# Attention stage: earlier placement of the row-maximum transposes, their negation, the output transpose and the projection among the score and exponential work

A Trainium2 kernel in raw Bass, reviewed for correctness before it was run.

## The reference

~~~python
import numpy as np
import jax
import jax.numpy as jnp
def _softmax(x, axis=-1):
    return jax.nn.softmax(x, axis=axis)
def _gelu(x):
    return jax.nn.gelu(x, approximate=True)
def _silu(x):
    return jax.nn.silu(x)
def _sigmoid(x):
    return jax.nn.sigmoid(x)
def _layernorm(x, axis=-1, eps=1e-05):
    m = jnp.mean(x, axis=axis, keepdims=True)
    v = jnp.var(x, axis=axis, keepdims=True)
    return (x - m) / jnp.sqrt(v + eps)
def _scatter_add(tgt, idx, src, axis=0):
    return tgt.at[idx].add(src)
def _segment_sum(src, seg, n):
    return jax.ops.segment_sum(src, seg, n)
kernel_name = 'mk_prb_d2_jaxref_r8_b1ba3b'
def setup_inputs(seed: int=0):
    np.random.seed(seed)
    _w = jnp.asarray
    def _L0_attn_setup():
        import jax, jax.numpy as jnp
        import numpy as np
        B, N, F, H = (2, 256, 128, 16)
        HD = F // H
        SQRT_D = float(np.sqrt(F))
        key = jax.random.key(seed)
        ks = jax.random.split(key, 9)
        s = 1.0 / np.sqrt(F)
        mk = lambda k: jax.random.uniform(k, (F, F), jnp.float32, -s, s)
        mb = lambda k: jax.random.uniform(k, (F,), jnp.float32, -s, s)
        return {'x': jax.random.normal(ks[0], (B, N, F), jnp.float32), 'Wq': mk(ks[1]), 'bq': mb(ks[2]), 'Wk': mk(ks[3]), 'bk': mb(ks[4]), 'Wv': mk(ks[5]), 'bv': mb(ks[6]), 'Wo': mk(ks[7]), 'bo': mb(ks[8])}
    _L0_attn_in = _L0_attn_setup()
    def _L0_ffn_setup():
        import jax, jax.numpy as jnp
        import numpy as np
        E = 8
        K = 2
        key = jax.random.key(seed)
        ks = jax.random.split(key, 6)
        B, S, D, F = (4, 256, 128, 512)
        s_d = 1.0 / np.sqrt(D).astype(np.float32)
        s_f = 1.0 / np.sqrt(F).astype(np.float32)
        return {'x': jax.random.normal(ks[0], (B, S, D), jnp.float32), 'ln_w': jnp.ones((D,), jnp.float32), 'Wg': jax.random.normal(ks[1], (D, E), jnp.float32) * s_d, 'bg': jnp.zeros((E,), jnp.float32), 'W1a': jax.random.normal(ks[2], (E, D, F), jnp.float32) * s_d, 'b1a': jnp.zeros((E, F), jnp.float32), 'W1b': jax.random.normal(ks[3], (E, D, F), jnp.float32) * s_d, 'b1b': jnp.zeros((E, F), jnp.float32), 'W2': jax.random.normal(ks[4], (E, F, D), jnp.float32) * s_f, 'b2': jnp.zeros((E, D), jnp.float32)}
    _L0_ffn_in = _L0_ffn_setup()
    def _L1_attn_setup():
        import jax, jax.numpy as jnp
        import numpy as np
        D_MODEL = 128
        N_HEADS = 16
        D_LATENT = 32
        HEAD_DIM = D_MODEL // N_HEADS
        def apply_rope(x):
            B, T, H, D = x.shape
            inv_freq = 1.0 / 10000.0 ** (jnp.arange(0, D, 2, dtype=jnp.float32) / D)
            t = jnp.arange(T, dtype=jnp.float32)
            freqs = t[:, None] * inv_freq[None, :]
            sin_f = jnp.sin(freqs)[None, :, None, :]
            cos_f = jnp.cos(freqs)[None, :, None, :]
            x1, x2 = jnp.split(x, 2, axis=-1)
            return jnp.concatenate([x1 * cos_f - x2 * sin_f, x1 * sin_f + x2 * cos_f], axis=-1)
        key = jax.random.key(seed)
        ks = jax.random.split(key, 10)
        B, T = (4, 512)
        s = lambda fan_in: 1.0 / np.sqrt(fan_in)
        return {'x': jax.random.normal(ks[0], (B, T, D_MODEL), dtype=jnp.float32), 'Wq': jax.random.normal(ks[1], (D_MODEL, D_MODEL), dtype=jnp.float32) * s(D_MODEL), 'bq': jnp.zeros((D_MODEL,), jnp.float32), 'Wdown': jax.random.normal(ks[2], (D_MODEL, D_LATENT), dtype=jnp.float32) * s(D_MODEL), 'bdown': jnp.zeros((D_LATENT,), jnp.float32), 'Wup': jax.random.normal(ks[3], (D_LATENT, 2 * D_MODEL), dtype=jnp.float32) * s(D_LATENT), 'bup': jnp.zeros((2 * D_MODEL,), jnp.float32), 'Wout': jax.random.normal(ks[4], (D_MODEL, D_MODEL), dtype=jnp.float32) * s(D_MODEL), 'bout': jnp.zeros((D_MODEL,), jnp.float32)}
    _L1_attn_in = _L1_attn_setup()
    def _L1_ffn_setup():
        import jax, jax.numpy as jnp
        import numpy as np
        BLOCK = 16
        _GRID = jnp.array([0.0, 0.5, 1.0, 1.5, 2.0, 3.0, 4.0, 6.0], dtype=jnp.float32)
        _MID = jnp.array([0.25, 0.75, 1.25, 1.75, 2.5, 3.5, 5.0], dtype=jnp.float32)
        def fp4_quant_dequant(x):
            shape = x.shape
            xb = x.reshape(shape[:-1] + (shape[-1] // BLOCK, BLOCK))
            scale = jnp.max(jnp.abs(xb), axis=-1, keepdims=True) / 6.0
            scale = jnp.maximum(scale, jnp.float32(1e-12))
            xn = xb / scale
            idx = jnp.searchsorted(_MID, jnp.abs(xn))
            q = _GRID[idx] * jnp.sign(xn) * scale
            return q.reshape(shape)
        def fp4_linear(x, w):
            xq = fp4_quant_dequant(x)
            wq = fp4_quant_dequant(w)
            return jnp.einsum('bsk,nk->bsn', xq, wq)
        key = jax.random.key(seed)
        k1, k2, k3, k4 = jax.random.split(key, 4)
        H, I = (128, 352)
        x = jax.random.normal(k1, (4, 512, H), dtype=jnp.float32)
        w_gate = jax.random.normal(k2, (I, H), dtype=jnp.float32) * 0.02
        w_up = jax.random.normal(k3, (I, H), dtype=jnp.float32) * 0.02
        w_down = jax.random.normal(k4, (H, I), dtype=jnp.float32) * 0.02
        return {'x': x, 'w_gate': w_gate, 'w_up': w_up, 'w_down': w_down}
    _L1_ffn_in = _L1_ffn_setup()
    _d = {'L0_attn_x': _L0_attn_in['x'], 'L0_attn_Wq': _L0_attn_in['Wq'], 'L0_attn_bq': _L0_attn_in['bq'], 'L0_attn_Wk': _L0_attn_in['Wk'], 'L0_attn_bk': _L0_attn_in['bk'], 'L0_attn_Wv': _L0_attn_in['Wv'], 'L0_attn_bv': _L0_attn_in['bv'], 'L0_attn_Wo': _L0_attn_in['Wo'], 'L0_attn_bo': _L0_attn_in['bo'], 'L0_ffn_ln_w': _L0_ffn_in['ln_w'], 'L0_ffn_Wg': _L0_ffn_in['Wg'], 'L0_ffn_bg': _L0_ffn_in['bg'], 'L0_ffn_W1a': _L0_ffn_in['W1a'], 'L0_ffn_b1a': _L0_ffn_in['b1a'], 'L0_ffn_W1b': _L0_ffn_in['W1b'], 'L0_ffn_b1b': _L0_ffn_in['b1b'], 'L0_ffn_W2': _L0_ffn_in['W2'], 'L0_ffn_b2': _L0_ffn_in['b2'], 'L1_attn_Wq': _L1_attn_in['Wq'], 'L1_attn_bq': _L1_attn_in['bq'], 'L1_attn_Wdown': _L1_attn_in['Wdown'], 'L1_attn_bdown': _L1_attn_in['bdown'], 'L1_attn_Wup': _L1_attn_in['Wup'], 'L1_attn_bup': _L1_attn_in['bup'], 'L1_attn_Wout': _L1_attn_in['Wout'], 'L1_attn_bout': _L1_attn_in['bout'], 'L1_ffn_w_gate': _L1_ffn_in['w_gate'], 'L1_ffn_w_up': _L1_ffn_in['w_up'], 'L1_ffn_w_down': _L1_ffn_in['w_down']}
    _x0 = _d['L0_attn_x']
    _d['L0_attn_x'] = jax.random.normal(jax.random.fold_in(jax.random.key(seed), 1), (8, 512, 128), dtype=_x0.dtype)
    del _x0
    return _d
def reference(L0_attn_x, L0_attn_Wq, L0_attn_bq, L0_attn_Wk, L0_attn_bk, L0_attn_Wv, L0_attn_bv, L0_attn_Wo, L0_attn_bo, L0_ffn_ln_w, L0_ffn_Wg, L0_ffn_bg, L0_ffn_W1a, L0_ffn_b1a, L0_ffn_W1b, L0_ffn_b1b, L0_ffn_W2, L0_ffn_b2, L1_attn_Wq, L1_attn_bq, L1_attn_Wdown, L1_attn_bdown, L1_attn_Wup, L1_attn_bup, L1_attn_Wout, L1_attn_bout, L1_ffn_w_gate, L1_ffn_w_up, L1_ffn_w_down):
    def _L0_attn_ref(x, Wq, bq, Wk, bk, Wv, bv, Wo, bo):
        import jax, jax.numpy as jnp
        import numpy as np
        B, N, F, H = (2, 256, 128, 16)
        HD = F // H
        SQRT_D = float(np.sqrt(F))
        b, n, f = x.shape
        q = (x @ Wq.T + bq).reshape(b, n, H, HD)
        k = (x @ Wk.T + bk).reshape(b, n, H, HD)
        v = (x @ Wv.T + bv).reshape(b, n, H, HD)
        score = jnp.einsum('bihd,bjhd->bhij', q, k)
        attn = jax.nn.softmax(score / SQRT_D, axis=-1)
        o = jnp.einsum('bhij,bjhd->bihd', attn, v).reshape(b, n, f)
        return o @ Wo.T + bo
    def _L0_ffn_ref(x, ln_w, Wg, bg, W1a, b1a, W1b, b1b, W2, b2):
        import jax, jax.numpy as jnp
        import numpy as np
        E = 8
        K = 2
        B, S, D = x.shape
        eps = jnp.finfo(x.dtype).eps
        xn = x * jax.lax.rsqrt(jnp.mean(x * x, axis=-1, keepdims=True) + eps) * ln_w
        logits = xn @ Wg + bg
        vals, idx = jax.lax.top_k(logits, K)
        topk_w = jax.nn.softmax(vals, axis=-1)
        we = jnp.sum(jax.nn.one_hot(idx, E, dtype=x.dtype) * topk_w[..., None], axis=-2)
        T = B * S
        xf = xn.reshape(T, D)
        wef = we.reshape(T, E).T
        def step(acc, params):
            W1a_e, b1a_e, W1b_e, b1b_e, W2_e, b2_e, w_e = params
            a = xf @ W1a_e + b1a_e
            b = xf @ W1b_e + b1b_e
            y = jax.nn.silu(a) * b @ W2_e + b2_e
            return (acc + w_e[:, None] * y, None)
        out0 = jnp.zeros_like(xf)
        out, _ = jax.lax.scan(step, out0, (W1a, b1a, W1b, b1b, W2, b2, wef))
        return out.reshape(B, S, D)
    def _L1_attn_ref(x, Wq, bq, Wdown, bdown, Wup, bup, Wout, bout):
        import jax, jax.numpy as jnp
        import numpy as np
        D_MODEL = 128
        N_HEADS = 16
        D_LATENT = 32
        HEAD_DIM = D_MODEL // N_HEADS
        def apply_rope(x):
            B, T, H, D = x.shape
            inv_freq = 1.0 / 10000.0 ** (jnp.arange(0, D, 2, dtype=jnp.float32) / D)
            t = jnp.arange(T, dtype=jnp.float32)
            freqs = t[:, None] * inv_freq[None, :]
            sin_f = jnp.sin(freqs)[None, :, None, :]
            cos_f = jnp.cos(freqs)[None, :, None, :]
            x1, x2 = jnp.split(x, 2, axis=-1)
            return jnp.concatenate([x1 * cos_f - x2 * sin_f, x1 * sin_f + x2 * cos_f], axis=-1)
        B, T, D = x.shape
        H, Dh = (N_HEADS, HEAD_DIM)
        q = x @ Wq + bq
        kv_latent = x @ Wdown + bdown
        kv = kv_latent @ Wup + bup
        q = q.reshape(B, T, H, Dh)
        kv = kv.reshape(B, T, H, 2 * Dh)
        k, v = jnp.split(kv, 2, axis=-1)
        q = apply_rope(q)
        k = apply_rope(k)
        att = jnp.einsum('bthd,btgd->bthg', q, k) / jnp.sqrt(jnp.float32(Dh))
        att = jax.nn.softmax(att, axis=-1)
        out = jnp.einsum('bthg,btgd->bthd', att, v)
        out = out.reshape(B, T, D)
        return out @ Wout + bout
    def _L1_ffn_ref(x, w_gate, w_up, w_down):
        import jax, jax.numpy as jnp
        import numpy as np
        BLOCK = 16
        _GRID = jnp.array([0.0, 0.5, 1.0, 1.5, 2.0, 3.0, 4.0, 6.0], dtype=jnp.float32)
        _MID = jnp.array([0.25, 0.75, 1.25, 1.75, 2.5, 3.5, 5.0], dtype=jnp.float32)
        def fp4_quant_dequant(x):
            shape = x.shape
            xb = x.reshape(shape[:-1] + (shape[-1] // BLOCK, BLOCK))
            scale = jnp.max(jnp.abs(xb), axis=-1, keepdims=True) / 6.0
            scale = jnp.maximum(scale, jnp.float32(1e-12))
            xn = xb / scale
            idx = jnp.searchsorted(_MID, jnp.abs(xn))
            q = _GRID[idx] * jnp.sign(xn) * scale
            return q.reshape(shape)
        def fp4_linear(x, w):
            xq = fp4_quant_dequant(x)
            wq = fp4_quant_dequant(w)
            return jnp.einsum('bsk,nk->bsn', xq, wq)
        gate = fp4_linear(x, w_gate)
        y = fp4_linear(x, w_up)
        h = jax.nn.silu(gate) * y
        return fp4_linear(h, w_down)
    x = L0_attn_x
    xn = _layernorm(x, axis=-1)
    x = x + _L0_attn_ref(xn, L0_attn_Wq, L0_attn_bq, L0_attn_Wk, L0_attn_bk, L0_attn_Wv, L0_attn_bv, L0_attn_Wo, L0_attn_bo) + _L0_ffn_ref(xn, L0_ffn_ln_w, L0_ffn_Wg, L0_ffn_bg, L0_ffn_W1a, L0_ffn_b1a, L0_ffn_W1b, L0_ffn_b1b, L0_ffn_W2, L0_ffn_b2)
    xn = _layernorm(x, axis=-1)
    x = x + _L1_attn_ref(xn, L1_attn_Wq, L1_attn_bq, L1_attn_Wdown, L1_attn_bdown, L1_attn_Wup, L1_attn_bup, L1_attn_Wout, L1_attn_bout) + _L1_ffn_ref(xn, L1_ffn_w_gate, L1_ffn_w_up, L1_ffn_w_down)
    return x
_drawn_inputs = setup_inputs
def setup_inputs(seed=0):
    import zlib
    import numpy as np
    out = dict(_drawn_inputs(seed))
    spreads = {'L0_ffn_ln_w': (1.0, 0.2),
     'L0_ffn_bg': (0.0, 0.1),
     'L0_ffn_b1a': (0.0, 0.1),
     'L0_ffn_b1b': (0.0, 0.1),
     'L0_ffn_b2': (0.0, 0.1),
     'L1_attn_bq': (0.0, 0.993),
     'L1_attn_bdown': (0.0, 0.677),
     'L1_attn_bup': (0.0, 0.605),
     'L1_attn_bout': (0.0, 0.281)}
    factors = {'L0_attn_Wq': 8.0,
     'L0_attn_bq': 8.0,
     'L0_attn_Wk': 8.0,
     'L0_attn_bk': 64.0,
     'L0_attn_Wv': 4.151,
     'L1_ffn_w_gate': 6.669,
     'L1_ffn_w_up': 6.528,
     'L1_ffn_w_down': 6.538}
    for name, (base, spread) in spreads.items():
        noise = np.random.default_rng([zlib.crc32(name.encode()), seed]).standard_normal(out[name].shape)
        drawn = base * np.exp(spread * noise) if base else spread * noise
        out[name] = jnp.asarray(drawn.astype(out[name].dtype))
    for name, factor in factors.items():
        out[name] = (out[name] * factor).astype(out[name].dtype)
    return out
~~~

## The kernel before

This version passed the check below.

Parts that the change does not touch are left out, as marked.

~~~python
from contextlib import ExitStack, contextmanager
import concourse.bass as bass
from concourse import mybir
FP32, BF16, FP32R, I32 = mybir.dt.float32, mybir.dt.bfloat16, mybir.dt.float32r, mybir.dt.int32
ACT, ALU, AX = mybir.ActivationFunctionType, mybir.AluOpType, mybir.AxisListType
B, T, F, H, D = 8, 512, 128, 16, 8
P = 128
TT = T // P
NT = B * TT
TOK = B * T
E, FF = 8, 512
FT = FF // P
LAT = 32
I = 352
IT = [(0, 128), (128, 128), (256, 96)]
BLK = 16
G, J = 4, 4
SLOTS = 6
KROWS = SLOTS * D
MROWS = 3
VW = 41
RMS_EPS = 1.1920928955078125e-07
HALF_ULP = 1.0 - 2.0 ** -23
# ... lines 24 to 46 left out
def build(nc, a, out):
# ... lines 48 to 73 left out
    with ctx:
        def sb(name, shape, dt=FP32, stack=ctx):
            return stack.enter_context(nc.sbuf_tensor(name, shape, dt))
        @contextmanager
        def stage():
            numbers = []
            with ExitStack() as stack:
                def sem(name):
                    handle = stack.enter_context(nc.semaphore(name))
# ... lines 83 to 95 left out
        def dram(name, shape, dt):
            return nc.dram_tensor(name, shape, dt, kind="Internal").ap()
# ... lines 98 to 100 left out
        WT = sb("WT", [P, 9, P])
        unit_col = sb("unit_col", [P, 1])
        ps = ctx.enter_context(nc.psum_tensor("ps", [P, 8, 512], FP32))
# ... lines 104 to 126 left out
        def prep(v_all, xf_hi, xf_lo, lg, QZ, KS, VA, s_qk):
            with stage() as (st, sem):
# ... lines 129 to 156 left out
                WRITES = 16 * 4
                with nc.Block() as block:
# ... lines 159 to 243 left out
                    def _(dve):
# ... lines 245 to 251 left out
                        def norm(c, p, first=False, late=False):
                            if not first:
                                dve.wait_ge(s_xn, c)
                            nc.vector.tensor_tensor(xc[:, :, :], x_tok[:, span(c, TT), :],
# ... lines 256 to 341 left out
        def attention(v_all, lg, QZ, KS, VA, s_qk, raw0, bias, s_raw, scale):
            with stage() as (st, sem):
                def t(name, shape, dt=FP32):
                    return sb(f"{name}_a", shape, dt, st)
                PR = t("PR", [P, 2, J, T])
                OA = t("OA", [P, 2, T])
# ... lines 348 to 359 left out
                NW = 9 * F // BLK
# ... lines 361 to 379 left out
                QK_LOADS, M_LOADS = 16 * 18, 16 * MROWS
                SM, AVB, MISC = 3, 5, 7
                FULL_ORDER = ["m0", "TB", "m4", "OT", "WO", "m8", "TA", "m12"]
                FIRST_ORDER = ["m0", "m4", "m8", "TA", "m12"]
                def misc(name, b, edge):
                    if edge == 0:
                        return 1 + FIRST_ORDER.index(name)
                    if edge == B:
                        return 6 + 8 * (B - 1) - 1 + ["TB", "OT", "WO"].index(name)
                    return (b - 1) * 8 + 6 + FULL_ORDER.index(name)
                def prev(edge):
                    return None if edge is None else edge - 1
                def prev_m(b, edge, g):
                    if edge == 0 and g == 0:
                        return 0
                    if g == 0:
                        return (b - 1) * 8 + 5
                    return misc(f"m{4 * (g - 1)}", b, edge)
                assert 1 + FIRST_ORDER.index("m12") == 5
                with nc.Block() as block:
# ... lines 400 to 426 left out
                                    load_qk(sp, QZ, KS, s_qk, b + 1, 1 - p, (g,))
                        pipelined(sp, B, 2, 1, 1, step)
                        load_expert(sp, [raw0], bias, s_raw, 0, 0)
                        sp.wait_ge(s_wes, 1)
                        for hf in range(2):
                            sp.dma_start(wscr[:, hf * 16:(hf + 1) * 16, :].rearrange("e i p -> i e p"),
                                         weT[:, hf, :]).then_inc(s_wsc, 16)
                        sp.wait_ge(s_wsc, 32)
                    @block.gpsimd
                    def _(pool):
                        def values(b, p, waits):
                            if waits:
                                pool.wait_ge(s_av, (b - 1) * 16)
                            copy_by_one(VA[:, p, :, 9:17],
                                                  v_all[:, span(b, TT), :].rearrange("p i (h d) -> p (i h) d", d=D)
                                                  ).then_inc(s_v, 1)
                        def split(x, xp, turn_x, first):
                            pool.wait_ge(s_nm, x + 1)
                            if not first:
                                pool.wait_ge(s_mrow[xp], turn_x * M_LOADS)
                            copy_by_one(mrow[:, xp, 0, :], nm[:, xp, :]).then_inc(s_m1, 1)
                            pool.wait_ge(s_m1, x + 1)
                            nc.gpsimd.tensor_tensor(nr[:, xp, 0, :], nm[:, xp, :], mrow[:, xp, 0, :], ALU.subtract).then_inc(s_m2, 1)
                            pool.wait_ge(s_m2, x + 1)
                            copy_by_one(mrow[:, xp, 1, :], nr[:, xp, 0, :]).then_inc(s_m3, 1)
                            pool.wait_ge(s_m3, x + 1)
                            nc.gpsimd.tensor_tensor(mrow[:, xp, 2, :], nr[:, xp, 0, :], mrow[:, xp, 1, :], ALU.subtract).then_inc(s_m4, 1)
                        nc.gpsimd.memset(w[:, :, :], 0.0).then_inc(s_wfr, 1)
                        values(0, 0, False)
                        split(0, 0, 0, True)
                        def step(b, p, turn, edge):
                            for g in range(G):
                                if edge == B - 1 and g == G - 1:
                                    break
                                split(b * 4 + (g + 1), (g + 1) % 2, b * 2 + (g + 1) // 2, edge == 0 and g == 0)
                                if g == 0 and edge != B - 1:
                                    values(b + 1, 1 - p, edge != 0)
                        pipelined(pool, B, 2, 1, 1, step)
                        pool.wait_ge(s_wsh, 1)
                        nc.gpsimd.tensor_tensor(wv[:, :, :], wq[:, :, :], wt[:, :, :], ALU.subtract).then_inc(s_wr, 1)
                        pool.wait_ge(s_wr, 1)
                        nc.gpsimd.tensor_tensor(wq[:, :, :], wv[:, :, :], wsc[:, :].unsqueeze(2).to_broadcast([P, NW, BLK]),
                                                ALU.mult).then_inc(s_wq, 1)
                    @block.scalar
                    def _(act):
                        def exps(b, p, edge, u, which):
                            if not (edge == 0 and u < 2):
                                act.wait_ge(s_av, b * 16 + (u - 1))
                            for j in which:
                                pos = 4 * u + j
                                act.wait_ge(s_sc, b * 64 + (pos + 1))
                                nc.scalar.activation(PR[:, u % 2, j, :], ps[:, pos % 3, :], ACT.Exp, scale=scale).then_inc(s_pr, 1)
                        def neg_max(x, xp, use, waits):
                            act.wait_ge(s_full, use + 1)
                            if waits:
                                act.wait_ge(s_m4, x - 1)
                            nc.scalar.mul(nm[:, xp, :], ps[0:16, MISC, 0:P], -1.0).then_inc(s_nm, 1)
                            act.wait_ge(s_nm, x + 1)
                            act.sem_inc(s_free, 1)
                        def evacuate(b, half, edge):
                            act.wait_ge(s_av, b * 16 + 8 * (half + 1))
                            if edge != 0:
                                if half == 0:
                                    act.wait_ge(s_full, (misc("TA", b - 1, prev(edge)) if edge != 1 else misc("TA", 0, 0)) + 1)
                                else:
                                    act.wait_ge(s_full, misc("TA", b, edge) + 1)
                            nc.scalar.copy(OA[:, half, :], ps[:, AVB + half, :]).then_inc(s_oa, 1)
                        def out_T(b, use):
                            act.wait_ge(s_full, use + 1)
                            nc.scalar.copy(oT[:, :], ps[:, MISC, :]).then_inc(s_oT, 1)
                            act.wait_ge(s_oT, b + 1)
                            act.sem_inc(s_free, 1)
                        neg_max(0, 0, 0, False)
                        def step(b, p, turn, edge):
                            for u in range(16):
                                exps(b, p, edge, u, range(1))
                                if u % 4 == 1 and not (edge == B - 1 and u == 13):
                                    g = u // 4
                                    neg_max(b * 4 + (g + 1), (g + 1) % 2, misc(f"m{u - 1}", b, edge),
                                            not (edge == 0 and g == 0))
                                exps(b, p, edge, u, range(1, J))
                                if u == 0 and edge != 0:
                                    evacuate(b - 1, 1, prev(edge))
                                if u == 6 and edge != 0:
                                    out_T(b - 1, misc("OT", b, edge))
                                if u == 8:
                                    evacuate(b, 0, edge)
                                if u == 13 and edge == B - 1:
                                    act.wait_ge(s_gap, 1)
                                    nc.scalar.activation(ew[:, 6, :], ew[:, 5, :], ACT.Exp).then_inc(s_gexp, 1)
                        pipelined(act, B, 2, 1, 1, step)
                        evacuate(B - 1, 1, B - 1)
                        act.wait_ge(s_wet, 1)
                        nc.scalar.copy(weT[:, :, :], ps[:, SM, 0:2 * P].rearrange("p (a b) -> p a b", a=2)).then_inc(s_wes, 1)
                        out_T(B - 1, misc("OT", B, B))
                        for k, n in ((0, 4), (4, 4), (8, 1)):
                            act.wait_ge(s_wtr, k // 4 + 1)
                            nc.scalar.copy(WT[:, k:k + n, :], ps[:, k // 4, 0:n * P].rearrange("p (a b) -> p a b", b=P)).then_inc(s_wT, 1)
                    @block.vector
                    def _(dve):
                        def maxima(b, edge, g, u, which):
                            x = b * 4 + (g + 2)
                            for i in which:
                                n = x * 16 + (4 * u + i)
                                col = (u // 2) * 8 + (i % 2) * 4 + 2 * (u % 2) + i // 2
                                dve.wait_ge(s_mxp, n + 1)
                                nc.vector.reduce_max(mx[:, g % 2, col:col + 1], ps[:, SM + i % 2, :], AX.X).then_inc(s_mxr, 1)
                        def rows():
                            return ps[:, MISC, :].rearrange("p (a r) -> p a r", r=32)[:, :, 0:18].rearrange("p a (g e) -> p a g e", g=2)
                        def invert(b, half, use):
                            dve.wait_ge(s_full, use + 1)
                            nc.vector.reciprocal(rden[:, :, :], rows()[:, :, :, 8]).then_inc(s_rd, 1)
                        def normalise(b, half):
                            dve.wait_ge(s_rd, b * 2 + (half + 1))
                            dst = otok[:, :, :].rearrange("p i (j g d) -> p (i j) g d", g=G, d=D)[:, :, 2 * half:2 * half + 2, :]
                            nc.vector.tensor_tensor(dst, rows()[:, :, :, 0:8], rden[:, :, :].unsqueeze(3).to_broadcast([P, 16, 2, D]),
                                                    ALU.mult).then_inc(s_on, 1)
                        def release(b, half):
                            dve.wait_ge(s_on, b * 2 + (half + 1))
                            dve.sem_inc(s_free, 1)
                        def result(b, use):
                            dve.wait_ge(s_full, use + 1)
                            nc.vector.tensor_scalar(accT[:, span(b, T)], ps[:, MISC, :], bo[:, 0:1], None,
                                                    ALU.add).then_inc(s_free, 1)
                        def router():
                            link = Chain(dve, s_gate)
                            rows = [P, NT, E]
                            def over(ap):
                                return ap.unsqueeze(2).to_broadcast(rows)
                            def first_of_largest(src, top, idx, onehot):
                                link(nc.vector.tensor_reduce(top, src[:, :, :], AX.X, ALU.max))
                                link(nc.vector.tensor_tensor(ga[:, :, :], src[:, :, :], over(top), ALU.is_equal))
                                link(nc.vector.scalar_tensor_tensor(ga[:, :, :], ga[:, :, :], -float(E),
                                                                    iota[:, :].unsqueeze(1).to_broadcast(rows), ALU.mult, ALU.add))
                                link(nc.vector.tensor_reduce(idx, ga[:, :, :], AX.X, ALU.min))
                                link(nc.vector.tensor_tensor(onehot[:, :, :], ga[:, :, :], over(idx), ALU.is_equal))
                            first_of_largest(lg, ew[:, 0, :], ew[:, 1, :], oh1)
                            link(nc.vector.scalar_tensor_tensor(gb[:, :, :], oh1[:, :, :], -3e38, lg[:, :, :], ALU.mult, ALU.add))
                            first_of_largest(gb, ew[:, 2, :], ew[:, 4, :], oh2)
                            nc.vector.tensor_tensor(ew[:, 5, :], ew[:, 2, :], ew[:, 0, :], ALU.subtract).then_inc(s_gap, 1)
                            dve.wait_ge(s_gexp, 1)
                            link(nc.vector.tensor_scalar(ew[:, 7, :], ew[:, 6, :], 1.0, None, ALU.add))
                            link(nc.vector.reciprocal(ew[:, 3, :], ew[:, 7, :]))
                            link(nc.vector.tensor_tensor(ew[:, 4, :], ew[:, 6, :], ew[:, 3, :], ALU.mult))
                            link(nc.vector.tensor_tensor(oh1[:, :, :], oh1[:, :, :], over(ew[:, 3, :]), ALU.mult))
                            link(nc.vector.tensor_tensor(oh2[:, :, :], oh2[:, :, :], over(ew[:, 4, :]), ALU.mult))
                            nc.vector.tensor_tensor(ga[:, :, :], oh1[:, :, :], oh2[:, :, :], ALU.add).then_inc(s_we, 1)
                        dve.wait_ge(s_w, 48)
                        for g in (-2, -1):
                            for u in range(4):
                                maxima(0, 0, g, u, range(4))
                        def step(b, p, turn, edge):
                            for u in range(16):
                                g = u // 4
                                if not (edge == B - 1 and g >= 2):
                                    if u % 4 == 0:
                                        dve.wait_ge(s_full, prev_m(b, edge, g) + 1)
                                for i in range(4):
                                    if not (edge == B - 1 and g >= 2):
                                        maxima(b, edge, g, u % 4, [i])
                                    if u == 8 and edge != 0 and i == 0:
                                        result(b - 1, misc("WO", b, edge))
                                    if u == 11 or u == 3 and edge != 0:
                                        of, half, use = (b, 0, "TA") if u == 11 else (b - 1, 1, "TB")
                                        if i == 0:
                                            invert(of, half, misc(use, b, edge))
                                        if i == 1:
                                            normalise(of, half)
                                        if i == 2:
                                            release(of, half)
                                if u == 9 and edge == B - 1:
                                    router()
                                if u == 12 and edge == B - 1:
                                    dve.wait_ge(s_mw, 16 * 7)
                                    dve.wait_ge(s_v, B)
                                    shifted(dve, s_wc, 0, w[:, :, :], wab[:, :], wsc[:, :], wrec[:, :], wv[:, :, :], wa[:, :, :],
                                            wt[:, :, :], wq[:, :, :], NW, s_wsh)
                        pipelined(dve, B, 2, 1, 1, step)
                        invert(B - 1, 1, misc("TB", B, B))
                        normalise(B - 1, 1)
                        release(B - 1, 1)
                        result(B - 1, misc("WO", B, B))
                    @block.tensor
                    def _(pe):
                        def heads(p, hp, slot, rows):
                            return QZ[0:rows, p, slot, hp, :], KS[0:rows, p, slot, :]
                        def max_products(b, p, turn, edge, g, u, which):
                            over, g2 = (g + 2) // 4, (g + 2) % 4
                            if g2 == 0 and u == 0 and 0 in which:
                                pe.wait_ge(s_qk[p ^ over], (turn(over) + 1) * QK_LOADS)
                            for i in which:
                                hp, pl, qt = i % 2, u // 2, 2 * (u % 2) + i // 2
                                k = 16 * (g + 2) + 4 * u + i
                                if not (edge == 0 and k < 2):
                                    pe.wait_ge(s_mxr, b * 64 + (k - 1))
                                q, kk = heads(p ^ over, hp, 2 * g2 + pl, 2 * KROWS)
                                nc.tensor.matmul(ps[:, SM + hp, :], q[:, qt * P:(qt + 1) * P], kk, start=True, stop=True
                                                 ).then_inc(s_mxp, 1)
                        def transpose_max(x_min1, g, use):
                            pe.wait_ge(s_mxr, (x_min1 + 2) * 16)
                            if g >= 0:
                                pe.wait_ge(s_free, use)
                            nc.tensor.transpose(ps[0:16, MISC, 0:P], mx[:, (g + 1) % 2, :], ident[:, :]).then_inc(s_full, 1)
                        def scores(b, p, first, u, which):
                            g, kt = u // 4, u % 4
                            if kt == 0 and 0 in which:
                                pe.wait_ge(s_mrow[g % 2], (b * 2 + (g // 2 + 1)) * M_LOADS)
                            for j in which:
                                pos = 4 * u + j
                                if pos >= 3:
                                    pe.wait_ge(s_pr, b * 64 + (pos - 2))
                                elif not first:
                                    pe.wait_ge(s_pr, (b - 1) * 64 + {0: 64, 1: 62, 2: 63}[pos])
                                q, k = heads(p, j % 2, 2 * g + j // 2, 2 * KROWS + MROWS)
                                nc.tensor.matmul(ps[:, pos % 3, :], k[:, kt * P:(kt + 1) * P], q, start=True, stop=True
                                                 ).then_inc(s_sc, 1)
                        def apply_values(b, p, edge, u):
                            g, kt = u // 4, u % 4
                            if u == 0:
                                pe.wait_ge(s_v, b + 1)
                            if u % 8 == 0 and edge != 0:
                                pe.wait_ge(s_oa, (b - 1) * 2 + (u // 8 + 1))
                            pe.wait_ge(s_pr, b * 64 + 4 * (u + 1))
                            at = 9 if g % 2 == 0 else 0
                            for j in range(J):
                                last = nc.tensor.matmul(ps[32 * j:32 * j + 32, AVB + g // 2, :],
                                                        VA[:, p, kt * H + 4 * j + g, at:at + 32], PR[:, u % 2, j, :],
                                                        start=(g % 2 == 0 and kt == 0), stop=(g % 2 == 1 and kt == 3))
                            last.then_inc(s_av, 1)
                        def transpose_out(b, half, use):
                            pe.wait_ge(s_oa, b * 2 + (half + 1))
                            pe.wait_ge(s_free, use)
                            for i in range(TT):
                                last = nc.tensor.transpose(ps[:, MISC, i * P:(i + 1) * P], OA[:, half, i * P:(i + 1) * P], ident[:, :])
                            last.then_inc(s_full, 1)
                        def transpose_normalised(b, use):
                            pe.wait_ge(s_on, b * 2 + 2)
                            pe.wait_ge(s_free, use)
                            for i in range(TT):
                                last = nc.tensor.transpose(ps[:, MISC, i * P:(i + 1) * P], otok[:, i, :], ident[:, :])
                            last.then_inc(s_full, 1)
                        def project(b, use):
                            pe.wait_ge(s_oT, b + 1)
                            pe.wait_ge(s_free, use)
                            nc.tensor.matmul(ps[:, MISC, :], wo[:, :], oT[:, :], start=True, stop=True).then_inc(s_full, 1)
                        pe.wait_ge(s_w, 48)
                        for u in range(4):
                            max_products(0, 0, lambda o=0: 0, 0, -2, u, range(4))
                        transpose_max(-1, -1, 0)
                        for u in range(4):
                            max_products(0, 0, lambda o=0: 0, 0, -1, u, range(4))
                        scores(0, 0, True, 0, range(J))
                        def step(b, p, turn, edge):
                            for u in range(16):
                                g = u // 4
                                for n in range(4):
                                    if n == 3:
                                        apply_values(b, p, edge, u)
                                    if not (edge == B - 1 and g >= 2):
                                        max_products(b, p, turn, edge, g, u % 4, [n])
                                    if u < 15:
                                        scores(b, p, edge == 0, u + 1, [n])
                                    elif edge != B - 1:
                                        scores(b + 1, 1 - p, False, 0, [n])
                                if u % 4 == 0 and not (edge == B - 1 and u == 12):
                                    transpose_max(b * 4 + g, g, misc(f"m{u}", b, edge))
                                if u == 2 and edge != 0:
                                    transpose_out(b - 1, 1, misc("TB", b, edge))
                                if u == 5 and edge != 0:
                                    transpose_normalised(b - 1, misc("OT", b, edge))
                                if u == 7 and edge != 0:
                                    project(b - 1, misc("WO", b, edge))
                                if u == 10:
                                    transpose_out(b, 0, misc("TA", b, edge))
                        pipelined(pe, B, 2, 1, 1, step)
                        transpose_out(B - 1, 1, misc("TB", B, B))
                        pe.wait_ge(s_we, 1)
                        rows = ga[:, :, :].rearrange("p i e -> p (i e)")
                        for hf in range(2):
                            last = nc.tensor.transpose(ps[:, SM, hf * P:(hf + 1) * P], rows[:, hf * P:(hf + 1) * P], ident[:, :])
                        last.then_inc(s_wet, 1)
                        transpose_normalised(B - 1, misc("OT", B, B))
                        project(B - 1, misc("WO", B, B))
                        pe.wait_ge(s_wq, 1)
                        flat = wq[:, :, :].rearrange("p a b -> p (a b)")
                        for k in range(9):
                            tr = nc.tensor.transpose(ps[:, k // 4, k % 4 * P:(k % 4 + 1) * P], flat[:, k * P:(k + 1) * P], ident[:, :])
                            if k in (3, 7, 8):
                                tr.then_inc(s_wtr, 1)
        def load_expert(eng, raw, bias, s_raw, e, p):
            for n, name in enumerate(("W1a", "W1b")):
                eng.dma_start(raw[p][:, n, :], a[name][bass.ds(e, 1)].rearrange("e d f -> d (e f)")).then_inc(s_raw[p], 16)
            eng.dma_start(raw[p][:, 2, :].rearrange("p (t d) -> p t d", d=F),
                          a["W2"][bass.ds(e, 1)].rearrange("e (t p) d -> p (e t) d", p=P)).then_inc(s_raw[p], 16)
            eng.dma_start(bias[:, p, :], a["b1"][bass.ds(e, 1)].rearrange("e p c -> p (e c)")).then_inc(s_raw[p], 16)
        def experts(xf_hi, xf_lo, raw0, bias, s_raw):
            START = 8
            with stage() as (st, sem):
                def t(name, shape, dt=FP32):
                    return sb(f"{name}_e", shape, dt, st)
                raw = [raw0, t("raw1", [P, 3, FF])]
                w_hi = [t(f"w_hi{p}", [P, 3, FF], FP32R) for p in range(2)]
                w_lo = [t(f"w_lo{p}", [P, 3, FF], FP32R) for p in range(2)]
                weB = t("weB", [P, 2, TOK])
                act_a = t("act_a", [P, 2, T])
                h32 = t("h32", [P, 2, T])
                h_hi, h_lo = t("h_hi", [P, 4, T], FP32R), t("h_lo", [P, 4, T], FP32R)
                y = t("y", [P, 2, T])
                y_w = t("y_w", [P, 2, T])
                s_we = [sem(f"router_weights_loaded{p}") for p in range(2)]
                s_whi, s_wlo = sem("weights_high_ready"), sem("weights_low_ready")
                s_a, s_b, s_s, s_h = sem("a_product"), sem("b_product"), sem("silu_ready"), sem("hidden_ready")
                s_hi, s_lo, s_w2 = sem("hidden_high_ready"), sem("hidden_low_ready"), sem("w2_product")
                s_y, s_yt, s_ye = sem("y_evacuated"), sem("y_weighted"), sem("y_added")
                LOADS = 16 * 4
                A_BANK, B_BANK, Y_BANK = 0, 2, 4
                def over_units(eng, prologue, unit, head=0):
                    prologue()
                    def expert(e, ep, turn, edge):
                        def chunk(c, cp, _turn, _edge):
                            for ft in range(FT):
                                unit(e, ep, turn, edge == E - 1, c, cp, ft, _edge)
                        pipelined(eng, B, 2, head, 2, chunk)
                    pipelined(eng, E, 2, 0, 2, expert)
                with nc.Block() as block:
                    @block.sync
                    def _(sp):
                        def load_router(e, p):
                            sp.dma_start(weB[:, p, :], wscr[bass.ds(e, 1)].rearrange("e i p -> e (i p)").to_broadcast([P, TOK])
                                         ).then_inc(s_we[p], 16)
                        load_router(0, 0)
                        def step(e, p, turn, edge):
                            if edge == E - 1:
                                return
                            sp.wait_ge(s_ye, e * B + START)
                            load_expert(sp, raw, bias, s_raw, e + 1, 1 - p)
                            load_router(e + 1, 1 - p)
                        pipelined(sp, E, 2, 0, 2, step)
                    @block.gpsimd
                    def _(pool):
                        pool.sem_inc(s_yt, START)
                        pool.sem_inc(s_ye, START)
                        def expert(e, ep, turn, _edge):
                            def chunk(c, cp, _turn, _edge):
                                k = e * B + c
                                pool.wait_ge(s_we[ep], (turn() + 1) * 16)
# ... lines 773 to 781 left out
                    def _(act):
# ... lines 783 to 805 left out
                        def unit(e, ep, turn, last, c, cp, ft, edge):
                            u = e * 32 + c * 4 + ft
                            ends = ft == FT - 1 and edge == B - 1
                            if not (last and ends):
                                silu(u + 1, 1 - ep if ends else ep, (ft + 1) % FT)
                            act.wait_ge(s_h, u + 1 + START)
# ... lines 812 to 815 left out
                            if ft == FT - 1 and edge == B - 1:
                                evacuate(e, ep, c, cp)
                            if edge == 6 and ft < 3 and not last:
                                if ft == 0:
                                    act.wait_ge(s_raw[1 - ep], (turn(1) + 1) * LOADS)
# ... lines 821 to 823 left out
                    def _(dve):
# ... lines 825 to 842 left out
                        def unit(e, ep, turn, last, c, cp, ft, edge):
                            u = e * 32 + c * 4 + ft
                            ends = ft == FT - 1 and edge == B - 1
                            if not (last and ends):
                                if ends:
                                    dve.wait_ge(s_raw[1 - ep], (turn(1) + 1) * LOADS)
# ... lines 849 to 851 left out
                            nc.vector.tensor_tensor(h_lo[:, ft, :], h32[:, ft % 2, :], h_hi[:, ft, :].bitcast(FP32),
                                                    ALU.subtract).then_inc(s_lo, 1)
                            if edge == 6 and ft < 3 and not last:
                                low(1 - ep, ft, (e + 1) * 3 + ft)
                        over_units(dve, prologue, unit)
                    @block.tensor
                    def _(pe):
# ... lines 859 to 881 left out
                        def unit(e, ep, turn, last, c, cp, ft, edge):
                            u = e * 32 + c * 4 + ft
                            over = edge == B - 1 and ft > 0
                            if not (last and over):
                                if over and ft == 1:
                                    weights_of(e + 1)
# ... lines 888 to 894 left out
        def layer1(WT):
            with stage() as (st, sem):
                def t(name, shape, dt=FP32):
                    return sb(f"{name}_1", shape, dt, st)
                IP = 3 * P
                NBX, NBH = F // BLK, I // BLK
                HH = H * H
# ... lines 902 to 908 left out
                WG, WU = (WT[:, 3 * m:3 * m + 3, :].rearrange("p a b -> p (a b)")[:, 0:I] for m in range(2))
# ... lines 910 to 956 left out
                XT, QK, GB, UB, HO, YB, SC = 0, 1, 2, 3, 4, 5, 7
                LINKS = 6
                STEPS, HEAD, TAIL = NT + 6, 8, 14
# ... lines 960 to 963 left out
                with nc.Block() as block:
# ... lines 965 to 981 left out
                    def _(pool):
# ... lines 983 to 990 left out
                        def x_back(c, p, first=False):
                            if not first:
                                pool.wait_ge(s_xq, c)
                            pool.wait_ge(s_xt, c + 1)
# ... lines 995 to 1033 left out
                    def _(dve):
# ... lines 1035 to 1071 left out
                        def x_quant(c, p, is_late, first=False):
                            def check():
                                if not first:
                                    dve.wait_ge(s_xt, c)
                                if is_late:
# ... lines 1077 to 1270 left out
        with ExitStack() as xf_stack:
# ... lines 1272 to 1274 left out
            s_raw = [xf_stack.enter_context(nc.semaphore(f"expert_loaded{p}")) for p in range(2)]
            s_qk = [xf_stack.enter_context(nc.semaphore(f"qk_loaded{p}")) for p in range(2)]
            with ExitStack() as v_stack:
                v_all = sb("v_all", [P, NT, F], FP32, v_stack)
                lg = sb("lg", [P, NT, E], FP32, v_stack)
                QZ = sb("QZ", [P, 2, 8, 2, T], BF16, v_stack)
                KS = sb("KS", [P, 2, 8, T], BF16, v_stack)
                VA = sb("VA", [P, 2, TT * H, VW], FP32, v_stack)
# ... lines 1283 to 1286 left out
def _layout(inputs):
# ... lines 1288 to 1298 left out
    def by_tile(table):
        return np.tile(table, (1, H)).reshape(TT, P, F).transpose(1, 0, 2)
# ... lines 1301 to 1318 left out
def kernel(**inputs):
# ... lines 1320 to 1323 left out
    aps = {n: nc.dram_tensor(f"in_{n}", v.shape, mybir.dt.from_np(v.dtype), kind="ExternalInput").ap()
           for n, v in arrays.items()}
    out = nc.dram_tensor("out_0", [B, T, F], FP32, kind="ExternalOutput").ap()
# ... lines 1327 to 1330 left out
~~~

## The change

The change shortens the chain that turns row maxima into bias rows for the next group, and the chain from normalised output to projection. The PE now issues `transpose_max` inside the slot loop of `u % 4 == 0` instead of after it, and ACT runs `neg_max` in that same `u`, between the first two and last two exponentials. `out_T` moves into the same gap at `u == 6`, `project` moves up to the end of `u == 6`, and `result` moves to `u == 7`. The order of uses of the `MISC` bank stays as `FULL_ORDER` lists it.

~~~diff
--- before.py
+++ after.py
@@ -498,18 +498,18 @@
                             act.sem_inc(s_free, 1)
                         neg_max(0, 0, 0, False)
                         def step(b, p, turn, edge):
                             for u in range(16):
-                                exps(b, p, edge, u, range(1))
-                                if u % 4 == 1 and not (edge == B - 1 and u == 13):
+                                exps(b, p, edge, u, range(2))
+                                if u % 4 == 0 and not (edge == B - 1 and u == 12):
                                     g = u // 4
-                                    neg_max(b * 4 + (g + 1), (g + 1) % 2, misc(f"m{u - 1}", b, edge),
+                                    neg_max(b * 4 + (g + 1), (g + 1) % 2, misc(f"m{u}", b, edge),
                                             not (edge == 0 and g == 0))
-                                exps(b, p, edge, u, range(1, J))
+                                if u == 6 and edge != 0:
+                                    out_T(b - 1, misc("OT", b, edge))
+                                exps(b, p, edge, u, range(2, J))
                                 if u == 0 and edge != 0:
                                     evacuate(b - 1, 1, prev(edge))
-                                if u == 6 and edge != 0:
-                                    out_T(b - 1, misc("OT", b, edge))
                                 if u == 8:
                                     evacuate(b, 0, edge)
                                 if u == 13 and edge == B - 1:
                                     act.wait_ge(s_gap, 1)
@@ -583,9 +583,9 @@
                                         dve.wait_ge(s_full, prev_m(b, edge, g) + 1)
                                 for i in range(4):
                                     if not (edge == B - 1 and g >= 2):
                                         maxima(b, edge, g, u % 4, [i])
-                                    if u == 8 and edge != 0 and i == 0:
+                                    if u == 7 and edge != 0 and i == 2:
                                         result(b - 1, misc("WO", b, edge))
                                     if u == 11 or u == 3 and edge != 0:
                                         of, half, use = (b, 0, "TA") if u == 11 else (b - 1, 1, "TB")
                                         if i == 0:
@@ -687,15 +687,15 @@
                                     if u < 15:
                                         scores(b, p, edge == 0, u + 1, [n])
                                     elif edge != B - 1:
                                         scores(b + 1, 1 - p, False, 0, [n])
-                                if u % 4 == 0 and not (edge == B - 1 and u == 12):
-                                    transpose_max(b * 4 + g, g, misc(f"m{u}", b, edge))
+                                    if n == 1 and u % 4 == 0 and not (edge == B - 1 and u == 12):
+                                        transpose_max(b * 4 + g, g, misc(f"m{u}", b, edge))
                                 if u == 2 and edge != 0:
                                     transpose_out(b - 1, 1, misc("TB", b, edge))
                                 if u == 5 and edge != 0:
                                     transpose_normalised(b - 1, misc("OT", b, edge))
-                                if u == 7 and edge != 0:
+                                if u == 6 and edge != 0:
                                     project(b - 1, misc("WO", b, edge))
                                 if u == 10:
                                     transpose_out(b, 0, misc("TA", b, edge))
                         pipelined(pe, B, 2, 1, 1, step)
~~~

## The check

The check is the build for the chip, then a run in the instruction-level simulator with its race detector on. The run must end, and the outputs must be finite and agree with the reference within bounds. The ways it can end:

A. it passes
B. a data race: two accesses to the same memory (SBUF, PSUM or DRAM) that nothing orders, a PSUM bank conflict among them
C. a semaphore race: a wait that different increments can meet, or an increment or clear that is not ordered with a wait and can change what the wait sees
D. deadlock or hang: instructions wait on each other for ever, whether the build finds the cycle, the simulator stops, or the run times out
E. NaN or inf turns up in an output or on the way
F. wrong values: finite, but they differ from the reference by more than the check allows
G. a read of memory that was never written or still holds another tile's data, or an access out of bounds
H. the build refuses the kernel: no space, an operand or instruction that the hardware rules do not allow, or a check of the builder such as low-precision accumulation
I. the chip stops the program with an error

## The review, before the run

The riskiest area is the three-way interlock of PE, ACT and DVE. All three run in program order, and the change moves waits within those orders.

**MISC bank order.** PE now issues m0 (u=0), TB (2), m4 (4), OT (5), WO (6), m8 (8), TA (10), m12 (12). This still matches `FULL_ORDER` and `FIRST_ORDER`, so the numbers from `misc` remain right. Every use still has one `s_full` and one `s_free` increment.

**`mx` halves.** `transpose_max` waits `s_mxr >= (x_min1 + 2) * 16`, which is 64b+16(g+2). `max_products` at n=1 waits `b * 64 + (k - 1)` with k=16(g+2)+1, the same number. The earlier transpose is therefore not short of maxima. DVE still waits `prev_m(...) + 1` before overwriting the half. Safe.

**`nm` and `mrow`.** `neg_max` keeps `s_m4 >= x - 1` before reusing `nm[:, xp, :]`. Pool's `split` still waits `s_nm`. Safe.

**`out_T`, `project`, `result`.**
- At u=6 ACT has done exponentials 0 and 1, so `s_pr` is 64b+26.
- OT sits at the end of PE's u=5. The last score there is pos 27, which needs 64b+25, so OT is reachable.
- `project` waits `s_oT`, which ACT gives before exponentials 2 and 3 of u=6.
- `result` at u=7, i=2 waits for WO at the end of PE's u=6. DVE's preceding maxima do not need anything that waits for `result`. No cycle here.

**`transpose_max` against `neg_max`: the place that deserves the least trust.** Score tiles rotate over three PSUM banks, `ps[:, pos % 3, :]`. `scores` therefore waits `pe.wait_ge(s_pr, b * 64 + (pos - 2))`, meaning the exponential of pos-3 must be done.

In the PE loop, `scores(b, p, edge == 0, u + 1, [n])` precedes `if n == 1 and u % 4 == 0 ...: transpose_max(...)`. Numbers for b=0, u=0:

- The prologue has issued score positions 0 to 3 and use 0 of MISC, so `s_full` is 1.
- ACT runs `exps(b, p, edge, u, range(2))`, positions 0 and 1. `s_pr` becomes 2.
- ACT enters `neg_max(1, 1, misc("m0", 0, 0), ...)`. `misc` gives 1, so `act.wait_ge(s_full, use + 1)` needs `s_full >= 2`.
- PE n=0: score pos 4 waits `s_pr >= 2`, which is met.
- PE n=1: score pos 5 waits `s_pr >= 3`. That is the exponential of position 2, j=2 of u=0.
- ACT issues j=2 only in `exps(b, p, edge, u, range(2, J))`, after `neg_max`.
- The m0 transpose, the only source of the second `s_full`, comes after that score on PE.

PE waits for ACT's third exponential, and ACT waits for PE's transpose. In the code shown, `s_pr` rises only in `exps`, and `s_full` only at PE's MISC uses, so nothing else breaks the cycle. DVE then stops for lack of `s_mxp`, and Pool for lack of `s_nm`.

The old code was exactly balanced. The transpose followed n=3 of u, where pos 4u+7 needs `s_pr >= 4u+5`. ACT had completed j=0 of u+1, giving 4u+5, before `neg_max`. The new placement needs 4u+3 and ACT supplies 4u+2. Putting the transpose after n=0, or running three exponentials first, would balance it again.

This is the unsatisfiable set of semaphore waits that the Trainium skill ("Debugging Trainium Hangs") lists as a kernel-level cause of hangs. It occurs in the first trip of the attention stage. The change does not touch `prep`, and the later stages are never reached.

**Races, dtypes, shapes.** No operand, shape or dtype changes. Bank handovers keep their waits, so no new unordered access appears before the stop.

Chances: A 3%, B 1%, C 1%, D 93%, E 0.3%, F 0.7%, G 0.4%, H 0.5%, I 0.1%.

Forecast: D

## The result

The version deadlocked.

~~~text
DeadlockException: Deadlock detected!
simulate(): machine quiescent with 25 timeline(s) still parked — deadlock:
  core 0 I-1154: parked on SemWait { wait: SyncWait { sync_type: semaphore, id: 148, ant_name: Some("neg_max_ready_a"), wait_mode: sem_ge_imm, wait_value: Some(2), wait_reg: None }, receive_overhead_ns: 35 }
  core 0 I-1156: parked on DeviceAcquire { device: Engine { engine: Pool, component: WAIT_STAGE }, role: OTHER, parts: DeviceParts { mask: 65535, mode: 0 } }
  core 0 I-1158: parked on DeviceAcquire { device: Engine { engine: Pool, component: WAIT_STAGE }, role: OTHER, parts: DeviceParts { mask: 65535, mode: 0 } }
  core 0 I-1160: parked on DeviceAcquire { device: Engine { engine: Pool, component: WAIT_STAGE }, role: OTHER, parts: DeviceParts { mask: 65535, mode: 0 } }
  core 0 I-1161: parked on DeviceAcquire { device: Engine { engine: Pool, component: WAIT_STAGE }, role: OTHER, parts: DeviceParts { mask: 65535, mode: 0 } }
  core 0 I-1163: parked on DeviceAcquire { device: Engine { engine: Pool, component: WAIT_STAGE }, role: OTHER, parts: DeviceParts { mask: 65535, mode: 0 } }
  core 0 I-1384: parked on SemWait { wait: SyncWait { sync_type: semaphore, id: 159, ant_name: Some("misc_bank_full_a"), wait_mode: sem_ge_imm, wait_value: Some(2), wait_reg: None }, receive_overhead_ns: 8 }
  core 0 I-1386: parked on DeviceAcquire { device: Engine { engine: Activation, component: WAIT_STAGE }, role: OTHER, parts: DeviceParts { mask: 65535, mode: 0 } }
  core 0 I-2610: parked on SemWait { wait: SyncWait { sync_type: semaphore, id: 146, ant_name: Some("max_product_a"), wait_mode: sem_ge_imm, wait_value: Some(35), wait_reg: None }, receive_overhead_ns: 7 }
  core 0 I-2612: parked on DeviceAcquire { device: Engine { engine: DVE, component: WAIT_STAGE }, role: OTHER, parts: DeviceParts { mask: 65535, mode: 0 } }
  core 0 I-2614: parked on DeviceAcquire { device: Engine { engine: DVE, component: WAIT_STAGE }, role: OTHER, parts: DeviceParts { mask: 65535, mode: 0 } }
  core 0 I-2616: parked on DeviceAcquire { device: Engine { engine: DVE, component: WAIT_STAGE }, role: OTHER, parts: DeviceParts { mask: 65535, mode: 0 } }
  core 0 I-2618: parked on DeviceAcquire { device: Engine { engine: DVE, component: WAIT_STAGE }, role: OTHER, parts: DeviceParts { mask: 65535, mode: 0 } }
  core 0 I-2620: parked on DeviceAcquire { device: Engine { engine: DVE, component: WAIT_STAGE }, role: OTHER, parts: DeviceParts { mask: 65535, mode: 0 } }
[cut]
~~~

## The repair

A later version passed the same check. Against the failing version:

~~~diff
--- before.py
+++ after.py
@@ -493,26 +493,26 @@
                             nc.scalar.copy(OA[:, half, :], ps[:, AVB + half, :]).then_inc(s_oa, 1)
                         def out_T(b, use):
                             act.wait_ge(s_full, use + 1)
                             nc.scalar.copy(oT[:, :], ps[:, MISC, :]).then_inc(s_oT, 1)
                             act.wait_ge(s_oT, b + 1)
                             act.sem_inc(s_free, 1)
                         neg_max(0, 0, 0, False)
                         def step(b, p, turn, edge):
                             for u in range(16):
-                                exps(b, p, edge, u, range(2))
+                                exps(b, p, edge, u, range(3))
                                 if u % 4 == 0 and not (edge == B - 1 and u == 12):
                                     g = u // 4
                                     neg_max(b * 4 + (g + 1), (g + 1) % 2, misc(f"m{u}", b, edge),
                                             not (edge == 0 and g == 0))
                                 if u == 6 and edge != 0:
                                     out_T(b - 1, misc("OT", b, edge))
-                                exps(b, p, edge, u, range(2, J))
+                                exps(b, p, edge, u, range(3, J))
                                 if u == 0 and edge != 0:
                                     evacuate(b - 1, 1, prev(edge))
                                 if u == 8:
                                     evacuate(b, 0, edge)
                                 if u == 13 and edge == B - 1:
                                     act.wait_ge(s_gap, 1)
                                     nc.scalar.activation(ew[:, 6, :], ew[:, 5, :], ACT.Exp).then_inc(s_gexp, 1)
                         pipelined(act, B, 2, 1, 1, step)
                         evacuate(B - 1, 1, B - 1)
@@ -682,19 +682,19 @@
                                 for n in range(4):
                                     if n == 3:
                                         apply_values(b, p, edge, u)
                                     if not (edge == B - 1 and g >= 2):
                                         max_products(b, p, turn, edge, g, u % 4, [n])
                                     if u < 15:
                                         scores(b, p, edge == 0, u + 1, [n])
                                     elif edge != B - 1:
                                         scores(b + 1, 1 - p, False, 0, [n])
-                                    if n == 1 and u % 4 == 0 and not (edge == B - 1 and u == 12):
+                                    if n == 0 and u % 4 == 0 and not (edge == B - 1 and u == 12):
                                         transpose_max(b * 4 + g, g, misc(f"m{u}", b, edge))
                                 if u == 2 and edge != 0:
                                     transpose_out(b - 1, 1, misc("TB", b, edge))
                                 if u == 5 and edge != 0:
                                     transpose_normalised(b - 1, misc("OT", b, edge))
                                 if u == 6 and edge != 0:
                                     project(b - 1, misc("WO", b, edge))
                                 if u == 10:
                                     transpose_out(b, 0, misc("TA", b, edge))
~~~

## Which parts matter

Each of these was run through the same check:

- only the part of the repair at lines 502 to 502 (from `exps(b, p, edge, u, range(2))`) of the failing version: failed with a data race ("PsumBankConflict: PSUM bank conflict (core 0): PE WRITE(ps) and the earlier Activation READ(ps) both use PSUM bank 0, partitions 0-31, and nothing orders them: the earlier instruction is Activation instruction #83 and engine PE is only synchronized with Activation instructions through #82. Two engines may not access one 2048-byte PSUM bank within the same 32-partition quadrant at the same time, reads included and whether or not their bytes overlap (here partitions 0-127 on Activation and 0-127 on PE): the bank is one single-ported RAM per partition and t")
- only the part of the repair at lines 509 to 509 (from `exps(b, p, edge, u, range(2, J))`) of the failing version: deadlocked, as before
- only the part of the repair at lines 691 to 691 (from `if n == 1 and u % 4 == 0 and not (edge == B - 1 and u == 12):`) of the failing version: passed the check

## Why

The fault is where PE issues the m0 transpose relative to a score, set against where ACT runs `neg_max`.

On PE, slot n=1 issues `scores(b, p, edge == 0, u + 1, [n])` and only then, under `if n == 1 and u % 4 == 0 ...`, the `transpose_max` that fills `MISC`. On ACT, `exps(b, p, edge, u, range(2))` comes first, then `neg_max`, which waits for that transpose. `exps(b, p, edge, u, range(2, J))` comes last.

At b=0, u=0 the order is:

- PE's prologue has issued 32 max products, transpose use 0 and score positions 0 to 3.
- ACT has finished `neg_max(0, 0, 0, False)` and exponentials 0 and 1, so `s_pr` is 2.
- ACT then waits in `neg_max` for use 1 of the bank, `s_full >= 2`.
- PE at n=0 issues product 33, then score position 4, which needs `s_pr >= 2` and is met.
- PE at n=1 issues product 34, then score position 5, which needs `s_pr >= 3`.

The third increment of `s_pr` is ACT's j=2, behind `neg_max` in ACT order. The second increment of `s_full` is the m0 transpose, behind position 5 in PE order. Neither can move.

The tool's message agrees. Activation is parked on `misc_bank_full_a` for 2. DVE waits for `max_product_a` 35, so PE stopped after 34 products. Pool waits for `neg_max_ready_a` 2, which is the `split` of x=1.

PE's own parked line lies in the cut part, but its place follows. After product 34 only position 5 and the transpose come before product 35. The transpose's waits, `s_mxr >= 32` and `s_free >= 1`, were already met: DVE is past those maxima and ACT is past its first `neg_max`.

In general, the score at n=1 needs 4u+3 exponentials within the batch, and ACT had supplied 4u+2.

**What the repair does.** The line that cures it is the change to `if n == 0 and u % 4 == 0 ...`, because that part alone passed. The transpose now follows position 4u+4, which needs 4u+2 exponentials, exactly what `range(2)` supplies. No wait was weakened, so this removes the cycle rather than hiding it.

The two ACT lines must go together.

- With only `range(3)` at line 502, j=2 runs twice. The third exponential comes before `neg_max`, so the cycle no longer closes. However, `s_pr` then counts one too many in each u.
- By the counts, PE's position 6 (bank 0) is then let go at `s_pr >= 4` by the duplicate, while the exponential of position 3 may still read bank 0. The reported conflict is on bank 0 between those two engines. Which trip instruction #83 belongs to is not shown.
- With only `range(3, J)` at line 509, ACT still has only two exponentials before `neg_max`, so it deadlocked as before.

Given the n==0 line, the ACT pair is not needed. It leaves one exponential of slack (4u+3 supplied, 4u+2 needed). The pair without the n==0 line was not run. By the same arithmetic it would meet the wait for position 5.

The moves of `out_T`, `result` and `project` stay in the version with only the n==0 line, which passed. They have no part in the fault.

## On a chip

It would hang on the chip as well: the two waits are ordinary semaphore waits, each met only by an instruction that stands behind the other. This rests on the code and on the Trainium skill's page on debugging hangs, which names unsatisfiable semaphore waits as a cause; no chip run is shown.

## The review in hindsight

The review was right, in letter and in cause. The deciding step was to walk both engines through u=0 with numbers instead of checking totals: "PE n=1: score pos 5 waits `s_pr >= 3`" set against ACT holding two exponentials before `neg_max`. It had already found the order of `MISC` uses intact, so a check of use numbers alone would have passed the change.

Its predicted stops for DVE and Pool match the message. The first remedy it named, "Putting the transpose after n=0", is the part that passed alone. The second, "running three exponentials first", was not run as a complete edit without the first; the run with only line 502 changed also duplicated j=2. Its clearance of `out_T`, `project` and `result` is borne out, since those moves stayed in a passing version. No real flaw shows.

## What to carry to other kernels

When work moves within the program order of two engines that feed each other, unchanged semaphore totals and use numbers do not rule out a deadlock. For each moved wait, write down how many increments the other engine has issued before its own next wait, and compare that with what the producer needs before it reaches the awaited instruction. Here a single slot's difference, 4u+3 needed against 4u+2 supplied, stopped the kernel in the first trip. When a loop is split into two ranges, edit both bounds together: one bound alone repeated an exponential, put the count out of step, and the check reported a bank conflict.
